# A change to a kernel

A Trainium2 kernel in raw Bass. Each change is traced through the code before it is run; then its result is given, and at the end why.

## The inputs

The reference program's inputs, by name, type and shape:

~~~text
x: float32 [8, 256, 256]
ctx_1024: float32 [8, 256, 256]
mask_BxS2_ff1: float32 [8, 256]
L0_xattn_W_Q: float32 [256, 256]
L0_xattn_b_Q: float32 [256]
L0_xattn_W_K: float32 [256, 256]
L0_xattn_b_K: float32 [256]
L0_xattn_W_V: float32 [256, 256]
L0_xattn_b_V: float32 [256]
L0_xattn_W_O: float32 [256, 256]
L0_xattn_b_O: float32 [256]
L0_ffn_gate_w: float32 [8, 256]
L0_ffn_expert_w: float32 [8, 256, 256]
L1_xattn_Wq: float32 [256, 256]
L1_xattn_bq: float32 [256]
L1_xattn_Wkv: float32 [256, 512]
L1_xattn_bkv: float32 [512]
L1_xattn_Wo: float32 [256, 256]
L1_xattn_bo: float32 [256]
L1_ffn_cn_w1: float32 [256, 256]
L1_ffn_cn_b1: float32 [256]
L1_ffn_cn_w2: float32 [256, 128]
L1_ffn_cn_b2: float32 [128]
L1_ffn_cn_w3: float32 [128, 64]
L1_ffn_cn_b3: float32 [64]
L1_ffn_cn_w4: float32 [64, 1]
L1_ffn_cn_b4: float32 [1]
L1_ffn_gc_w1: float32 [256, 128]
L1_ffn_gc_b1: float32 [128]
L1_ffn_gc_w2: float32 [128, 64]
L1_ffn_gc_b2: float32 [64]
L1_ffn_gc_w3: float32 [64, 1]
L1_ffn_gc_b3: float32 [1]
L1_ffn_adaptive_range: float32 [1]
L2_xattn_wq: float32 [256, 16]
L2_xattn_bq: float32 [16]
L2_xattn_wk: float32 [256, 16]
L2_xattn_bk: float32 [16]
L2_xattn_wv: float32 [256, 256]
L2_xattn_bv: float32 [256]
L2_xattn_wo: float32 [256, 256]
L2_xattn_bo: float32 [256]
L2_ffn_W_lin: float32 [256, 256]
L2_ffn_b_lin: float32 [256]
L2_ffn_gate_w: float32 [8, 256]
L2_ffn_left: float32 [8, 256, 4]
L2_ffn_right: float32 [8, 4, 256]
L3_xattn_Wq: float32 [256, 256]
L3_xattn_bq: float32 [256]
L3_xattn_Wk: float32 [256, 256]
L3_xattn_bk: float32 [256]
L3_xattn_Wv: float32 [256, 256]
L3_xattn_bv: float32 [256]
L3_ffn_w_gate: int32 [768, 256]
L3_ffn_w_up: int32 [768, 256]
L3_ffn_w_down: int32 [256, 768]
~~~

## The kernel

This version passes the check below. Parts that the changes do not touch are left out, as marked.

~~~python
import numpy as np
import concourse.bass as bass
from concourse import mybir
from contextlib import ExitStack
F32 = mybir.dt.float32
BF16 = mybir.dt.bfloat16
I32 = mybir.dt.int32
ALU = mybir.AluOpType
ACT = mybir.ActivationFunctionType
AX = mybir.AxisListType
P = 128
B, S, D = 8, 256, 256
LANES = 2
ITERS = B // LANES
T = S // P
KT = D // P
H, HD = 16, 16
GH = 4
ITEMS = LANES * H // GH
PARTS = 6
QPART = [0, 0, 1, 1, 0, 2]
KPART = [0, 1, 0, 1, 2, 0]
KR = PARTS * HD
KM = KR + 2
E = 8
R = 4
HID = 768
HT = HID // P
LAYERS = 8
EPS = 1e-5
OFF = -1.0e30
def cantor_mask():
    idx = np.arange(S)
    d = np.abs(idx[:, None] - idx[None, :])
    x, ok = d.copy(), np.ones_like(d, dtype=bool)
    for _ in range(7):
        ok &= x % 3 != 1
        x //= 3
    ok &= x == 0
    return ok | (d <= 64)
PACK = [
# ... lines 42 to 57 left out
COLS, CUTS = {}, [0]
# ... lines 59 to 65 left out
NCOLS = _at
CUTS.append(NCOLS)
IPACK = [("wg", KT * HID), ("wu", KT * HID), ("wd", HT * D)]
NI = sum(n for _, n in IPACK)
def program(nc, x_in, ctx_in, mask_in, pack, nomask, ipack, scratch, out):
    ctx = ExitStack()
    with ctx:
        def sb(name, shape, dt=F32):
            return ctx.enter_context(nc.sbuf_tensor(name, shape, dt))
        per = {}
        def sem(name, n=0):
            s = ctx.enter_context(nc.semaphore(name))
            per[s.name] = n
            return s
        def lane_sem(name, n):
            return [sem(f"{name}{b}", n) for b in range(LANES)]
        def nth(s, it, n):
            return it * per[s.name] + n
        w = sb("w", [P, NCOLS])
        wi = sb("wi", [P, NI])
        def W(name, *dims):
            at, p, n = COLS[name]
            v = w[0:p, at:at + n]
            return v.rearrange("p (a b) -> p a b", a=dims[0]) if dims else v
# ... lines 90 to 100 left out
        cin = [sb(f"cin{b}", [P, T, D]) for b in range(LANES)]
        mrow = [sb(f"mrow{b}", [1, S]) for b in range(LANES)]
        x = [sb(f"x{b}", [P, T, D]) for b in range(LANES)]
        xb = [sb(f"xb{b}", [P, T, D]) for b in range(LANES)]
        xh = [sb(f"xh{b}", [P, T, D]) for b in range(LANES)]
        xhT = [sb(f"xhT{b}", [P, KT, S]) for b in range(LANES)]
        ctxT = [sb(f"ctxT{b}", [P, KT, S]) for b in range(LANES)]
# ... lines 108 to 111 left out
        kf = [sb(f"kf{b}", [P, KT, S]) for b in range(LANES)]
        qf = [sb(f"qf{b}", [P, KT, S]) for b in range(LANES)]
        resid = [sb(f"resid{b}", [P, KT, S]) for b in range(LANES)]
        kparts = [sb(f"kparts{b}", [P, KT, 3, S], BF16) for b in range(LANES)]
        qparts = kparts
        KA = [sb(f"KA{b}", [KM, H, S], BF16) for b in range(LANES)]
        QA = [sb(f"QA{b}", [KM, H, S], BF16) for b in range(LANES)]
        vaug = [sb(f"vaug{b}", [P, T, H, 32]) for b in range(LANES)]
        mx = sb("mx", [P, 2, GH, T])
        mq = sb("mq", [P, 2, T, 2, GH], BF16)
        negm = sb("negm", [2 * GH, 2, S], BF16)
        PT = [sb(f"PT{i}", [P, GH, T, S]) for i in range(2)]
        OT = [sb(f"OT{i}", [P, S]) for i in range(2)]
# ... lines 125 to 149 left out
        AT = [sb(f"AT{b}", [P, KT, H]) for b in range(LANES)]
# ... lines 151 to 162 left out
        bank = [ctx.enter_context(nc.psum_tensor(f"bank{i}", [P, 512], F32)) for i in range(8)]
        dense = [[bank[4 * b + i] for i in range(4)] for b in range(LANES)]
# ... lines 165 to 167 left out
        w_in = [sem(f"w_in{n}") for n in range(len(CUTS) - 1)]
# ... lines 169 to 176 left out
        ctx_ps = lane_sem("ctx_ps", 1)
        ctx_t = lane_sem("ctx_t", 1)
# ... lines 179 to 184 left out
        x_new = lane_sem("x_new", LAYERS - 1)
        k_ps, v_ps, q_ps = (lane_sem(n, 2) for n in ("k_ps", "v_ps", "q_ps"))
        k_f, q_f, v_s = (lane_sem(n, 2) for n in ("k_f", "q_f", "v_s"))
        k_split, q_split = (lane_sem(n, 2) for n in ("k_split", "q_split"))
        k_out, q_out = (lane_sem(n, 2 * 16) for n in ("k_out", "q_out"))
# ... lines 190 to 214 left out
        third_pe, third_act, third_dve = lane_sem("third_pe", 7), lane_sem("third_act", 4), lane_sem("third_dve", 5)
        rank_pe, rank_act, rank_dve = lane_sem("rank_pe", 3), lane_sem("rank_act", 2), lane_sem("rank_dve", 2)
        last_pe, last_act, last_dve = lane_sem("last_pe", 6), lane_sem("last_act", 4), lane_sem("last_dve", 3)
# ... lines 218 to 220 left out
        DVE_LINKS, ACT_LINKS, POOL_LINKS = 0, 0, 0
# ... lines 222 to 225 left out
        MHA = {0: dict(k="wk0", bk="bk0", v="wv0", bv="bv0", q="wq0", o="wo0", bo="bo0"),
               1: dict(k="wk1", bk="bk1", v="wv1", bv="bv1", q="wq1", o="wo1", bo="bo1")}
        LANE = range(LANES)
        @block.sync
        def _(sp):
            def load(n):
                sp.dma_start(w[:, CUTS[n]:CUTS[n + 1]], pack[:, CUTS[n]:CUTS[n + 1]]).then_inc(w_in[n], 16)
# ... lines 233 to 243 left out
            def write(parts, which, out_s, split_s, b, r, m):
                sp.wait_ge(split_s[b], nth(split_s[b], r, m + 1))
                sp.dma_start(scratch[b, which].rearrange("(k p) c s -> p k c s", p=P),
                             parts[b][:, :, :, :]).then_inc(out_s[b], 16)
            def read(dst, which, part_of, out_s, rows_s, b, r, m):
                sp.wait_ge(out_s[b], nth(out_s[b], r, 16 * (m + 1)))
                for c in range(PARTS):
                    sp.dma_start(dst[b][c * HD:(c + 1) * HD, :, :],
                                 scratch[b, which, :, part_of[c], :].rearrange("(h d) s -> d h s", d=HD)
                                 ).then_inc(rows_s[b], 16)
            def keys(r, m):
                for b in LANE:
                    write(kparts, 1, k_out, k_split, b, r, m)
                for b in LANE:
                    read(KA, 1, KPART, k_out, k_rows, b, r, m)
            def queries(b, r, m):
                write(qparts, 0, q_out, q_split, b, r, m)
                read(QA, 0, QPART, q_out, q_rows, b, r, m)
# ... lines 262 to 303 left out
        def _(pool):
            chain = [0]
            per[pool_own.name] = POOL_N = 2 * LAYERS + 2 * 2
            def link(ins, it=None):
                chain[0] += 1
                ins.then_inc(pool_own, 1)
                pool.wait_ge(pool_own, chain[0] if it is None else base + it * POOL_N + chain[0])
            def norm(b, L, r, it):
                pool.wait_ge(stats[b], nth(stats[b], r, L + 1))
                link(pool.tensor_tensor(veps[b][:, :], mv[b][:, :, 1], epsm[:, :], ALU.add), it)
                pool.tensor_tensor(rstd[b][:, :], veps[b][:, :], powm[:, :], ALU.pow).then_inc(rstd_s[b], 1)
            def split_k(b, m, r, it):
                f, parts = kf, kparts
                pool.wait_ge(k_f[b], nth(k_f[b], r, m + 1))
                pool.tensor_tensor(resid[b][:, :, :], f[b][:, :, :], parts[b][:, :, 0, :], ALU.subtract)
                link(pool.tensor_tensor(parts[b][:, :, 1, :], f[b][:, :, :], parts[b][:, :, 0, :], ALU.subtract), it)
                pool.tensor_tensor(parts[b][:, :, 2, :], resid[b][:, :, :], parts[b][:, :, 1, :],
                                   ALU.subtract).then_inc(k_split[b], 1)
            def prepare(r, it=None):
                for b in LANE:
                    norm(b, 0, r, it)
                for b in LANE:
                    split_k(b, 0, r, it)
            link(pool.memset(powm[:, :], -0.5))
            link(pool.memset(epsm[:, :], EPS))
            prepare(0)
            for b in LANE:
                link(pool.memset(vaug[b][:, :, :, HD:32], 0.0))
                pool.memset(vaug[b][:, :, :, HD:HD + 1], 1.0).then_inc(ones_ready, 1)
            base = chain[0]
            for n in range(len(CUTS) - 1):
                pool.wait_ge(w_in[n], 16)
            pool.wait_ge(wi_in, 16)
            pool.tensor_scalar(wi[:, :], wi[:, :].bitcast(I32), 1.0 / 127.0, None, ALU.mult).then_inc(wi_ready, 1)
            with pool.Fori(0, ITERS) as it:
                chain[0] = 0
                def plus(b, bias, src=x):
                    for t in range(T):
                        last = pool.tensor_tensor(xb[b][:, t, :], src[b][:, t, :], W(bias), ALU.add)
                    last.then_inc(xb_s[b], 1)
# ... lines 344 to 360 left out
                        norm(b, L, it, it)
                        if bias:
                            plus(b, bias)
                prepare(it + 1, it)
                assert chain[0] == POOL_N, chain[0]
        @block.scalar
        def _(act):
            act.wait_ge(w_in[0], 16)
            def keys(b, m, r, ps):
                act.wait_ge(k_ps[b], nth(k_ps[b], r, m + 1))
                for k in range(KT):
                    act.activation(kparts[b][:, k, 0, :], ps[:, k * S:(k + 1) * S], ACT.Identity,
                                   bias=W(MHA[m]["bk"])[:, k:k + 1])
                    last = act.activation(kf[b][:, k, :], ps[:, k * S:(k + 1) * S], ACT.Identity,
                                          bias=W(MHA[m]["bk"])[:, k:k + 1])
                last.then_inc(k_f[b], 1)
            def context(b, r):
                act.wait_ge(ctx_ps[b], nth(ctx_ps[b], r, 1))
                act.copy(ctxT[b][:, :, :].rearrange("p k s -> p (k s)"), dense[b][0][:, :]).then_inc(ctx_t[b], 1)
            for b in LANE:
                context(b, 0)
            for b in LANE:
                keys(b, 0, 0, dense[b][0])
            act.wait_ge(small_ready, 1)
            with act.Fori(0, ITERS) as it:
                def evac_xhT(b, L):
                    act.wait_ge(xhT_ps[b], nth(xhT_ps[b], it, L + 1))
                    act.copy(xhT[b][:, :, :].rearrange("p k s -> p (k s)"), dense[b][0][:, :]).then_inc(xhT_s[b], 1)
                def queries(b, m):
                    act.wait_ge(q_ps[b], nth(q_ps[b], it, m + 1))
                    for k in range(KT):
                        last = act.activation(qf[b][:, k, :], dense[b][1][:, k * S:(k + 1) * S], ACT.Identity,
                                              bias=bqs[m][:, k:k + 1], scale=1.0 / HD ** 0.5)
                    last.then_inc(q_f[b], 1)
                def evac_att(b, m):
                    act.wait_ge(attT_ps[b], nth(attT_ps[b], it, m + 1))
                    act.copy(attT[b][:, :, :].rearrange("p k s -> p (k s)"), dense[b][0][:, :]).then_inc(attT_s[b], 1)
# ... lines 398 to 411 left out
                for m in range(2):
                    L = 2 * m
# ... lines 414 to 451 left out
                def glob(b, n):
                    act.wait_ge(gc_ps[b], nth(gc_ps[b], it, n))
                    if n == 1:
                        ins = act.copy(gcT[b][:, :], dense[b][3][:, 0:KT])
                    elif n == 2:
                        ins = act.activation(g1[b][:, :], dense[b][3][:, 4:5], ACT.Gelu, bias=W("gb1"))
                    elif n == 3:
                        ins = act.activation(g2[b][:, :], dense[b][3][0:64, 8:9].to_broadcast([64, P]), ACT.Gelu, bias=W("gb2"))
                    else:
                        ins = act.activation(tg[b][:, :], dense[b][3][:, 12:13], ACT.Tanh, bias=hb3[:, :], scale=0.5)
                    ins.then_inc(gc_s[b], 1)
                def turn(b, c):
                    if c == 0:
                        evac_xhT(b, 3)
                    else:
                        act.wait_ge(oT_ps[b], nth(oT_ps[b], it, c))
                        act.copy(xhT[b][:, :, :].rearrange("p k s -> p (k s)"), dense[b][0][:, :]).then_inc(oT_s[b], 1)
# ... lines 469 to 485 left out
                def last_key(b):
                    act.wait_ge(last_pe[b], nth(last_pe[b], it, 1))
                    for k in range(KT):
                        last = act.activation(kf[b][:, k, :], dense[b][3][:, k * S:(k + 1) * S], ACT.Identity,
                                              bias=W("bk3")[:, k:k + 1])
                    last.then_inc(last_act[b], 1)
# ... lines 492 to 508 left out
                for b in LANE:
                    evac_xhT(b, 4)
                    act.wait_ge(third_pe[b], nth(third_pe[b], it, 6))
                    act.activation(qh[b][:, :], dense[b][1][0:H, 0:S], ACT.Tanh, bias=hbaq[:, :], scale=0.5).then_inc(third_act[b], 1)
                for b in LANE:
                    evac_xhT(b, 5)
# ... lines 515 to 518 left out
                for b in LANE:
                    act.wait_ge(rank_pe[b], nth(rank_pe[b], it, 2))
                    act.copy(twT[b], dense[b][2][0:E * R, 0:S]).then_inc(rank_act[b], 1)
                for b in LANE:
                    evac_xhT(b, 6)
                for b in LANE:
                    act.wait_ge(last_pe[b], nth(last_pe[b], it, 3))
                    for k in range(KT):
                        last = act.activation(qf[b][:, k, :], dense[b][1][:, k * S:(k + 1) * S], ACT.Identity,
                                              bias=bqs[2][:, k:k + 1], scale=1.0 / HD ** 0.5)
                    last.then_inc(last_act[b], 1)
                for b in LANE:
                    act.wait_ge(last_dve[b], nth(last_dve[b], it, 3))
                    for t in range(T):
                        last = act.activation(att[b][:, t, :], dense[b][0][:, t * S:(t + 1) * S], ACT.Exp,
                                              bias=m1[b][:, t:t + 1], accum_out=rs[b][:, t:t + 1])
                    last.then_inc(last_act[b], 1)
                for b in LANE:
                    act.wait_ge(last_pe[b], nth(last_pe[b], it, 5))
                    act.copy(attT[b][:, :, :].rearrange("p k s -> p (k s)"), dense[b][1][:, :]).then_inc(last_act[b], 1)
                for b in LANE:
                    evac_xhT(b, 7)
                for k in range(HT):
                    for b in LANE:
                        act.wait_ge(gu_ps[b], nth(gu_ps[b], it, k + 1))
                        if k >= 2:
                            act.wait_ge(hid_s[b], nth(hid_s[b], it, k - 1))
                        act.activation(sg[b][:, k % 2, :], dense[b][1 + k % 2][:, 0:S], ACT.Silu).then_inc(silu_s[b], 1)
                    if k == 1:
                        for b in LANE:
                            context(b, it + 1)
                    if k >= 4:
                        act.wait_ge(q_out[k - 4], nth(q_out[k - 4], it, 16 * 2))
                        keys(k - 4, 0, it + 1, dense[k - 4][0])
        @block.vector
        def _(dve):
            chain = [0]
            per[dve_own.name] = DVE_N = 140
            def link(ins, it=None, part=False):
                chain[0] += 1
                ins.then_inc(dve_own, 1)
                dve.wait_ge(dve_own, chain[0] if it is None else base + it * DVE_N + chain[0])
                if part:
                    dve.memset(junk[:, :], 0.0)
            def norm(b, L, it, src=x):
                for t in range(T):
                    last = dve.bn_stats(bst[b][:, t, :], src[b][:, t, :])
                link(last, it, part=True)
                for t in range(T):
                    last = dve.bn_aggr(mv[b][:, t, :], bst[b][:, t, :])
                last.then_inc(stats[b], 1)
            def norm2(b, L, r, src=x):
                dve.wait_ge(rstd_s[b], nth(rstd_s[b], r, L + 1))
                for t in range(T):
                    last = dve.tensor_scalar(xh[b][:, t, :], src[b][:, t, :], mv[b][:, t, 0:1], rstd[b][:, t:t + 1],
                                             ALU.subtract, ALU.mult)
                last.then_inc(xh_s[b], 1)
            def prepare(r, it=None):
                for b in LANE:
                    dve.wait_ge(x_in_s[b], nth(x_in_s[b], r, 16))
                    norm(b, 0, it, xin)
                for b in LANE:
                    norm2(b, 0, r, xin)
# ... lines 582 to 584 left out
            prepare(0)
            dve.wait_ge(w_in[0], 16)
            dve.tensor_copy(identb[:, :], ident)
            for m, name in enumerate(("bq0", "bq1", "bq3")):
# ... lines 589 to 596 left out
                last = dve.tensor_copy(maskb[:, t, :], OT[t][:, :])
            last.then_inc(small_ready, 1)
            dve.wait_ge(small_ready, 1)
            base = chain[0]
            with dve.Fori(0, ITERS) as it:
                chain[0] = 0
                def update(b, L, ps, out_s, n, early, k):
                    dve.wait_ge(out_s[b], nth(out_s[b], it, n))
                    if early:
                        dve.wait_ge(xb_s[b], nth(xb_s[b], it, k))
                    src = xb if early else x
                    ins = dve.tensor_tensor(x[b][:, :, :].rearrange("p t d -> p (t d)"), ps,
                                            src[b][:, :, :].rearrange("p t d -> p (t d)"), ALU.add)
                    ins.then_inc(x_new[b], 1)
                    dve.wait_ge(x_new[b], nth(x_new[b], it, max(L, 1)))
                def values(b, m):
                    dve.wait_ge(v_ps[b], nth(v_ps[b], it, m + 1))
                    for t in range(T):
                        last = dve.tensor_tensor(
                            vaug[b][:, t, :, 0:HD],
                            dense[b][3][:, t * D:(t + 1) * D].rearrange("p (h d) -> p h d", h=H),
                            W(MHA[m]["bv"]).rearrange("p (h d) -> p h d", h=H), ALU.add)
                    last.then_inc(v_s[b], 1)
                def split(b, f, parts, s):
                    link(dve.tensor_copy(parts[b][:, :, 0, :], f[b][:, :, :]), it)
                    link(dve.tensor_tensor(f[b][:, :, :], f[b][:, :, :], parts[b][:, :, 0, :], ALU.subtract), it)
                    link(dve.tensor_copy(parts[b][:, :, 1, :], f[b][:, :, :]), it)
                    dve.tensor_tensor(parts[b][:, :, 2, :], f[b][:, :, :], parts[b][:, :, 1, :], ALU.subtract).then_inc(s[b], 1)
                def split_q(b, m):
                    dve.wait_ge(q_f[b], nth(q_f[b], it, m + 1))
                    dve.wait_ge(k_out[b], nth(k_out[b], it, 16 * (m + 1)))
                    split(b, qf, qparts, q_split)
                def choose(b):
                    dve.wait_ge(gate_ps[b], nth(gate_ps[b], it, 1))
                    v = dense[b][1][:, 0:T * E].rearrange("p (t e) -> p t e", t=T)
                    link(dve.tensor_reduce(m1[b][:, :], v, AX.X, ALU.max), it)
                    for t in range(T):
                        last = dve.scalar_tensor_tensor(r1[b][:, t, :], v[:, t, :], m1[b][:, t:t + 1], W("desc"),
                                                        ALU.is_equal, ALU.mult)
                    link(last, it)
                    link(dve.tensor_reduce(m2[b][:, :], r1[b][:, :, :], AX.X, ALU.max), it)
                    for t in range(T):
                        last = dve.tensor_scalar(one[b][:, t, :], r1[b][:, t, :], m2[b][:, t:t + 1], None, ALU.is_equal)
                    last.then_inc(one_s[b], 1)
# ... lines 641 to 671 left out
                for b in LANE:
# ... lines 673 to 675 left out
                    dve.tensor_copy(drep[b][:, :].rearrange("h (g d) -> h g d", d=HD),
                                    dg[b][:, :].unsqueeze(1).to_broadcast([H, P // HD, HD])).then_inc(third_dve[b], 1)
                for b in LANE:
                    dve.wait_ge(third_pe[b], nth(third_pe[b], it, 4))
                    dve.tensor_tensor(sx[b][:, :, :], dense[b][3][:, 0:H].unsqueeze(1).to_broadcast([P, KT, H]),
                                      W("pick", KT), ALU.mult).then_inc(third_dve[b], 1)
                for b in LANE:
                    values(b, 0)
                for m in range(2):
                    L = 2 * m
                    for s in range(ITEMS + 5):
# ... lines 687 to 718 left out
                    if m == 0:
# ... lines 720 to 727 left out
                        for n in range(T * 4):
                            experts(1, n)
                            if n == 0:
                                norm2(0, 2, it)
                                dve.wait_ge(w_in[3], 16)
                                values(0, 1)
                            if n == 5:
                                split_q(0, 1)
                        norm(1, 2, it)
                        values(1, 1)
                        norm2(1, 2, it)
                    else:
                        norm2(1, 3, it)
# ... lines 741 to 759 left out
                def third_query(b):
                    dve.wait_ge(third_act[b], nth(third_act[b], it, 4))
                    dve.tensor_scalar(qh[b][:, :], qh[b][:, :], 0.5, 0.5, ALU.mult, ALU.add).then_inc(third_dve[b], 1)
                def last_value(b):
                    dve.wait_ge(last_pe[b], nth(last_pe[b], it, 2))
                    for t in range(T):
                        last = dve.tensor_tensor(v3[b][:, t, :], dense[b][3][:, t * D:(t + 1) * D], W("bv3"), ALU.add)
                    last.then_inc(last_dve[b], 1)
                def logits(b):
                    dve.wait_ge(rank_pe[b], nth(rank_pe[b], it, 1))
                    v = dense[b][1][:, 0:T * 40].rearrange("p (t e) -> p t e", t=T)
                    link(dve.tensor_copy(sc[b][:, :, :], v), it)
                    link(dve.tensor_reduce(m2[b][:, :], sc[b][:, :, 0:E], AX.X, ALU.max), it)
                    dve.tensor_scalar(m1[b][:, :], m2[b][:, :], -1.0, None, ALU.mult).then_inc(rank_dve[b], 1)
# ... lines 774 to 827 left out
                for b in LANE:
                    dve.wait_ge(m_in_s[b], nth(m_in_s[b], it, 16))
                    dve.tensor_scalar(mrow[b][:, :], mrow[b][:, :], -1.0, 10000.0, ALU.add, ALU.mult).then_inc(last_dve[b], 1)
                for b in LANE:
                    dve.wait_ge(last_pe[b], nth(last_pe[b], it, 4))
                    link(dve.tensor_reduce(m2[b][:, :], dense[b][0][:, :].rearrange("p (t s) -> p t s", t=T), AX.X, ALU.max), it)
                    dve.tensor_scalar(m1[b][:, :], m2[b][:, :], -1.0, None, ALU.mult).then_inc(last_dve[b], 1)
                for b in LANE:
                    dve.wait_ge(last_act[b], nth(last_act[b], it, 3))
                    link(dve.reciprocal(m2[b][:, :], rs[b][:, :]), it)
                    dve.wait_ge(last_pe[b], nth(last_pe[b], it, 6))
                    for t in range(T):
                        last = dve.scalar_tensor_tensor(x[b][:, t, :], dense[b][3][:, t * D:(t + 1) * D], m2[b][:, t:t + 1],
                                                        x[b][:, t, :], ALU.mult, ALU.add)
                    last.then_inc(x_new[b], 1)
                    dve.wait_ge(x_new[b], nth(x_new[b], it, 6))
                    norm(b, 7, it)
                for b in LANE:
                    norm2(b, 7, it)
                for k in range(HT):
                    for b in LANE:
                        dve.wait_ge(silu_s[b], nth(silu_s[b], it, k + 1))
# ... lines 850 to 857 left out
        def _(pe):
            pe.wait_ge(w_in[0], 16)
            def project_T(ps, name, src, rows=KT):
                for k in range(rows):
                    for kk in range(KT):
                        last = pe.matmul(ps[:, k * S:(k + 1) * S], W(name, KT)[:, kk, k * P:(k + 1) * P],
                                         src[:, kk, :], start=(kk == 0), stop=(kk == KT - 1))
                return last
            def project(ps, name, src):
                for t in range(T):
                    for kk in range(KT):
                        last = pe.matmul(ps[:, t * D:(t + 1) * D], src[:, kk, t * P:(t + 1) * P],
                                         W(name, KT)[:, kk, :], start=(kk == 0), stop=(kk == KT - 1))
                return last
            def transpose_all(ps, src):
                for k in range(KT):
                    for t in range(T):
                        last = pe.transpose(ps[:, k * S + t * P:k * S + (t + 1) * P], src[:, t, k * P:(k + 1) * P], ident)
                return last
            def context(b, r):
                pe.wait_ge(c_in_s[b], nth(c_in_s[b], r, 16))
                transpose_all(dense[b][0], cin[b]).then_inc(ctx_ps[b], 1)
            def keys(b, r):
                pe.wait_ge(ctx_t[b], nth(ctx_t[b], r, 1))
                project_T(dense[b][0], "wk0", ctxT[b]).then_inc(k_ps[b], 1)
            for b in LANE:
                context(b, 0)
            for b in LANE:
                keys(b, 0)
            with pe.Fori(0, ITERS) as it:
                def norm(b, L):
                    pe.wait_ge(xh_s[b], nth(xh_s[b], it, L + 1))
                    transpose_all(dense[b][0], xh[b]).then_inc(xhT_ps[b], 1)
                def queries(b, m):
                    pe.wait_ge(xhT_s[b], nth(xhT_s[b], it, 2 * m + 1))
                    project_T(dense[b][1], MHA[m]["q"], xhT[b]).then_inc(q_ps[b], 1)
                def turn_att(b, m):
                    pe.wait_ge(att_s, nth(att_s, it, m * ITEMS + (b + 1) * ITEMS // LANES))
                    transpose_all(dense[b][0], att[b]).then_inc(attT_ps[b], 1)
                def att_out(b, m):
                    pe.wait_ge(attT_s[b], nth(attT_s[b], it, m + 1))
                    project(dense[b][1], MHA[m]["o"], attT[b]).then_inc(o_ps[b], 1)
                def gate(b):
                    pe.wait_ge(xhT_s[b], nth(xhT_s[b], it, 2))
                    for t in range(T):
                        for kk in range(KT):
                            last = pe.matmul(dense[b][1][:, t * E:(t + 1) * E], xhT[b][:, kk, t * P:(t + 1) * P],
                                             W("gate0", KT)[:, kk, :], start=(kk == 0), stop=(kk == KT - 1))
                    last.then_inc(gate_ps[b], 1)
                def experts(b, n):
                    t, i = n // 4, n % 4
                    if n >= 2:
                        pe.wait_ge(ex_used[b], nth(ex_used[b], it, n - 1))
                    for kk in range(KT):
                        last = pe.matmul(dense[b][2 + i % 2][:, :], xhT[b][:, kk, t * P:(t + 1) * P],
                                         W("exp0", KT)[:, kk, i * 512:(i + 1) * 512],
                                         start=(kk == 0), stop=(kk == KT - 1))
                    last.then_inc(ex_ps[b], 1)
                for b in LANE:
                    pe.wait_ge(ctx_t[b], nth(ctx_t[b], it, 1))
                    for t in range(T):
                        for kk in range(KT):
                            last = pe.matmul(dense[b][2][:, t * H:(t + 1) * H], ctxT[b][:, kk, t * P:(t + 1) * P],
                                             W("ak", KT)[:, kk, :], start=(kk == 0), stop=(kk == KT - 1))
                    last.then_inc(third_pe[b], 1)
                for b in LANE:
                    pe.wait_ge(k_f[b], nth(k_f[b], it, 1))
                    norm(b, 0)
                pe.wait_ge(w_in[1], 16)
                pe.wait_ge(small_ready, 1)
                pe.wait_ge(ones_ready, LANES)
# ... lines 929 to 951 left out
                        last = pe.matmul(dense[b][3][0:H, 0:D], sx[b][:, kk, :], W("ao", KT)[:, kk, :],
                                         start=(kk == 0), stop=(kk == KT - 1))
                    last.then_inc(third_pe[b], 1)
                for b in LANE:
                    pe.wait_ge(third_act[b], nth(third_act[b], it, 3))
                    project(dense[b][3], "wv0", ctxT[b]).then_inc(v_ps[b], 1)
                for m in range(2):
                    L = 2 * m
                    for s in range(ITEMS + 5):
                        j = m * ITEMS + s
                        for h in range(GH):
                            if s < ITEMS:
                                b, g = item[s]
                                hh = g * GH + h
                                if g == 0 and h == 0:
                                    pe.wait_ge(k_rows[b], nth(k_rows[b], it, 16 * PARTS * (m + 1)))
                                    pe.wait_ge(q_rows[b], nth(q_rows[b], it, 16 * PARTS * (m + 1)))
                                    if s == 0:
                                        for bb in LANE:
                                            pe.wait_ge(v_s[bb], nth(v_s[bb], it, m + 1))
                                if GH * j + h >= 3:
                                    pe.wait_ge(max_s, nth(max_s, it, GH * j + h - 2))
                                ps = s_bank[(GH * j + h) % 3]
                                for t in range(T):
# ... lines 976 to 1081 left out
                def turn(b, c):
                    if c:
                        pe.wait_ge(o_new[b], nth(o_new[b], it, c))
                        transpose_all(dense[b][0], (o2 if c == 1 else xh)[b]).then_inc(oT_ps[b], 1)
                    elif b == 1:
                        norm(1, 3)
# ... lines 1088 to 1115 left out
                def last_key(b):
                    pe.wait_ge(gc_s[b], nth(gc_s[b], it, 4))
                    project_T(dense[b][3], "wk3", ctxT[b]).then_inc(last_pe[b], 1)
                def last_value(b):
                    pe.wait_ge(last_act[b], nth(last_act[b], it, 1))
                    project(dense[b][3], "wv3", ctxT[b]).then_inc(last_pe[b], 1)
                def third_query(b):
                    norm(b, 4)
                    pe.wait_ge(xhT_s[b], nth(xhT_s[b], it, 5))
                    for kk in range(KT):
                        last = pe.matmul(dense[b][1][0:H, 0:S], W("aq", KT)[:, kk, :], xhT[b][:, kk, :],
                                         start=(kk == 0), stop=(kk == KT - 1))
                    last.then_inc(third_pe[b], 1)
                def third_out(b):
                    pe.wait_ge(third_dve[b], nth(third_dve[b], it, 5))
                    pe.wait_ge(third_act[b], nth(third_act[b], it, 3))
                    for t in range(T):
                        last = pe.matmul(dense[b][0][:, t * D:(t + 1) * D], qh[b][:, t * P:(t + 1) * P], mm[b][:, :],
                                         start=True, stop=True)
                    last.then_inc(third_pe[b], 1)
                def logits(b):
                    pe.wait_ge(xhT_s[b], nth(xhT_s[b], it, 6))
                    for t in range(T):
                        for kk in range(KT):
                            last = pe.matmul(dense[b][1][:, t * 40:(t + 1) * 40], xhT[b][:, kk, t * P:(t + 1) * P],
                                             W("gl", KT)[:, kk, :], start=(kk == 0), stop=(kk == KT - 1))
                    last.then_inc(rank_pe[b], 1)
                def linear(b):
                    pe.wait_ge(last_dve[b], nth(last_dve[b], it, 1))
                    for t in range(T):
                        for kk in range(KT):
                            pe.matmul(dense[b][3 - 3 * t][:, 0:D], xhT[b][:, kk, t * P:(t + 1) * P], W("lin", KT)[:, kk, :],
                                      start=(kk == 0), stop=False)
                def turn_low_rank(b):
                    pe.wait_ge(rank_dve[b], nth(rank_dve[b], it, 2))
                    for t in range(T):
                        last = pe.transpose(dense[b][2][0:E * R, t * P:(t + 1) * P], tw[b][:, t, :], ident)
                    last.then_inc(rank_pe[b], 1)
                def low_rank(b):
                    pe.wait_ge(rank_act[b], nth(rank_act[b], it, 2))
                    for t in range(T):
                        last = pe.matmul(dense[b][3 - 3 * t][:, 0:D], twT[b][:, t * P:(t + 1) * P], W("right"),
                                         start=False, stop=True)
                    last.then_inc(rank_pe[b], 1)
# ... lines 1160 to 1189 left out
                low_rank(0)
                turn_low_rank(1)
                low_rank(1)
                for b in LANE:
                    norm(b, 6)
                for b in LANE:
                    pe.wait_ge(xhT_s[b], nth(xhT_s[b], it, 7))
                    project_T(dense[b][1], "wq3", xhT[b]).then_inc(last_pe[b], 1)
                for b in LANE:
                    pe.wait_ge(last_act[b], nth(last_act[b], it, 1))
                    pe.wait_ge(last_act[b], nth(last_act[b], it, 2))
                    pe.wait_ge(last_dve[b], nth(last_dve[b], it, 2))
                    for t in range(T):
                        ps = dense[b][0][:, t * S:(t + 1) * S]
                        for kk in range(KT):
                            pe.matmul(ps, qf[b][:, kk, t * P:(t + 1) * P], kf[b][:, kk, :], start=(kk == 0), stop=False)
                        last = pe.matmul(ps, W("ones")[0:1, :], mrow[b][:, :], start=False, stop=True)
                    last.then_inc(last_pe[b], 1)
                for b in LANE:
                    pe.wait_ge(last_act[b], nth(last_act[b], it, 3))
                    transpose_all(dense[b][1], att[b]).then_inc(last_pe[b], 1)
                for b in LANE:
                    pe.wait_ge(last_act[b], nth(last_act[b], it, 4))
                    pe.wait_ge(last_dve[b], nth(last_dve[b], it, 1))
                    for t in range(T):
                        for kk in range(T):
                            last = pe.matmul(dense[b][3][:, t * D:(t + 1) * D], attT[b][:, kk, t * P:(t + 1) * P],
                                             v3[b][:, kk, :], start=(kk == 0), stop=(kk == T - 1))
                    last.then_inc(last_pe[b], 1)
                for b in LANE:
                    norm(b, 7)
                for b in LANE:
                    pe.wait_ge(xhT_s[b], nth(xhT_s[b], it, 8))
# ... lines 1223 to 1226 left out
                for k in range(HT):
# ... lines 1228 to 1232 left out
                                last = pe.matmul(dense[b][1 + k % 2][:, i * S:(i + 1) * S], ww[:, kk, k * P:(k + 1) * P],
                                                 xhT[b][:, kk, :], start=(kk == 0), stop=(kk == KT - 1))
                        last.then_inc(gu_ps[b], 1)
                    if k == 1:
                        for b in LANE:
                            context(b, it + 1)
                    if k == 3:
                        for b in LANE:
                            keys(b, it + 1)
                for b in LANE:
                    pe.wait_ge(hid_s[b], nth(hid_s[b], it, HT))
                    for t in range(T):
# ... lines 1245 to 1248 left out
def tiles(a):
    k, n = a.shape
    return a.reshape(k // P, P, n).transpose(1, 0, 2).reshape(P, -1)
def column(v):
    return v.reshape(-1, P).T
def everywhere(v):
    return np.broadcast_to(v.reshape(1, -1), (P, v.size))
def packed(a):
    wkv, bkv = a["L1_xattn_Wkv"], a["L1_xattn_bkv"]
    heads = np.arange(D) // HD
    parts = {
        "ident": np.eye(P, dtype=np.float32),
        "wk0": tiles(a["L0_xattn_W_K"]), "bk0": column(a["L0_xattn_b_K"]),
        "wv0": tiles(a["L0_xattn_W_V"]), "bv0": everywhere(a["L0_xattn_b_V"]),
# ... lines 1263 to 1278 left out
        "bak": np.tile(everywhere(a["L2_xattn_bk"]), (1, T)), "av": tiles(a["L2_xattn_wv"]),
# ... lines 1280 to 1296 left out
def kernel(**inputs):
# ... lines 1298 to 1310 left out
    aps = [nc.dram_tensor(n, v.shape, mybir.dt.from_np(v.dtype), kind="ExternalInput").ap() for n, v in arrays.items()]
    scratch = nc.dram_tensor("scratch", (LANES, 2, D, 3, S), BF16).ap()
    out = nc.dram_tensor("out", (B, S, D), F32, kind="ExternalOutput").ap()
# ... lines 1314 to 1317 left out
~~~

## The check

Each version is built for the chip and then run in the instruction-level simulator with its race detector on. The run must end, and the outputs must be finite and agree with the reference within bounds. A version can fail by a data race, a semaphore race, a deadlock, NaN or inf, wrong values, a read of memory that it has not written, or a refusal by the build. The simulator fills memory that was never written with NaN and refuses most reads of bytes that still belong to an earlier tile.

## Change 1, to the kernel above

~~~diff
--- before.py
+++ after.py
@@ -116,6 +116,7 @@
         qparts = kparts
         KA = [sb(f"KA{b}", [KM, H, S], BF16) for b in range(LANES)]
         QA = [sb(f"QA{b}", [KM, H, S], BF16) for b in range(LANES)]
+        k_of = (xb, kf)
         vaug = [sb(f"vaug{b}", [P, T, H, 32]) for b in range(LANES)]
         mx = sb("mx", [P, 2, GH, T])
         mq = sb("mq", [P, 2, T, 2, GH], BF16)
@@ -313,20 +314,20 @@
                 link(pool.tensor_tensor(veps[b][:, :], mv[b][:, :, 1], epsm[:, :], ALU.add), it)
                 pool.tensor_tensor(rstd[b][:, :], veps[b][:, :], powm[:, :], ALU.pow).then_inc(rstd_s[b], 1)
             def split_k(b, m, r, it):
-                f, parts = kf, kparts
+                f, parts = k_of[m], kparts
                 pool.wait_ge(k_f[b], nth(k_f[b], r, m + 1))
-                pool.tensor_tensor(resid[b][:, :, :], f[b][:, :, :], parts[b][:, :, 0, :], ALU.subtract)
-                link(pool.tensor_tensor(parts[b][:, :, 1, :], f[b][:, :, :], parts[b][:, :, 0, :], ALU.subtract), it)
-                pool.tensor_tensor(parts[b][:, :, 2, :], resid[b][:, :, :], parts[b][:, :, 1, :],
+                pool.tensor_tensor(parts[b][:, :, 1, :], f[b][:, :, :], parts[b][:, :, 0, :], ALU.subtract)
+                link(pool.tensor_tensor(f[b][:, :, :], f[b][:, :, :], parts[b][:, :, 0, :], ALU.subtract), it)
+                pool.tensor_tensor(parts[b][:, :, 2, :], f[b][:, :, :], parts[b][:, :, 1, :],
                                    ALU.subtract).then_inc(k_split[b], 1)
             def prepare(r, it=None):
                 for b in LANE:
                     norm(b, 0, r, it)
-                for b in LANE:
-                    split_k(b, 0, r, it)
             link(pool.memset(powm[:, :], -0.5))
             link(pool.memset(epsm[:, :], EPS))
             prepare(0)
+            for b in LANE:
+                split_k(b, 0, 0, None)
             for b in LANE:
                 link(pool.memset(vaug[b][:, :, :, HD:32], 0.0))
                 pool.memset(vaug[b][:, :, :, HD:HD + 1], 1.0).then_inc(ones_ready, 1)
@@ -361,6 +362,9 @@
                         norm(b, L, it, it)
                         if bias:
                             plus(b, bias)
+                    if L == 6:
+                        for b in LANE:
+                            split_k(b, 0, it + 1, it)
                 prepare(it + 1, it)
                 assert chain[0] == POOL_N, chain[0]
         @block.scalar
@@ -371,16 +375,16 @@
                 for k in range(KT):
                     act.activation(kparts[b][:, k, 0, :], ps[:, k * S:(k + 1) * S], ACT.Identity,
                                    bias=W(MHA[m]["bk"])[:, k:k + 1])
-                    last = act.activation(kf[b][:, k, :], ps[:, k * S:(k + 1) * S], ACT.Identity,
+                    last = act.activation(k_of[m][b][:, k, :], ps[:, k * S:(k + 1) * S], ACT.Identity,
                                           bias=W(MHA[m]["bk"])[:, k:k + 1])
                 last.then_inc(k_f[b], 1)
             def context(b, r):
                 act.wait_ge(ctx_ps[b], nth(ctx_ps[b], r, 1))
-                act.copy(ctxT[b][:, :, :].rearrange("p k s -> p (k s)"), dense[b][0][:, :]).then_inc(ctx_t[b], 1)
+                act.copy(ctxT[b][:, :, :].rearrange("p k s -> p (k s)"), dense[b][2][:, :]).then_inc(ctx_t[b], 1)
             for b in LANE:
                 context(b, 0)
             for b in LANE:
-                keys(b, 0, 0, dense[b][0])
+                keys(b, 0, 0, dense[b][2])
             act.wait_ge(small_ready, 1)
             with act.Fori(0, ITERS) as it:
                 def evac_xhT(b, L):
@@ -519,23 +523,36 @@
                 for b in LANE:
                     act.wait_ge(rank_pe[b], nth(rank_pe[b], it, 2))
                     act.copy(twT[b], dense[b][2][0:E * R, 0:S]).then_inc(rank_act[b], 1)
-                for b in LANE:
+                def last_query(b):
                     evac_xhT(b, 6)
-                for b in LANE:
                     act.wait_ge(last_pe[b], nth(last_pe[b], it, 3))
                     for k in range(KT):
                         last = act.activation(qf[b][:, k, :], dense[b][1][:, k * S:(k + 1) * S], ACT.Identity,
                                               bias=bqs[2][:, k:k + 1], scale=1.0 / HD ** 0.5)
                     last.then_inc(last_act[b], 1)
-                for b in LANE:
+                def last_exp(b):
                     act.wait_ge(last_dve[b], nth(last_dve[b], it, 3))
                     for t in range(T):
                         last = act.activation(att[b][:, t, :], dense[b][0][:, t * S:(t + 1) * S], ACT.Exp,
                                               bias=m1[b][:, t:t + 1], accum_out=rs[b][:, t:t + 1])
                     last.then_inc(last_act[b], 1)
-                for b in LANE:
+                def last_turn(b):
                     act.wait_ge(last_pe[b], nth(last_pe[b], it, 5))
                     act.copy(attT[b][:, :, :].rearrange("p k s -> p (k s)"), dense[b][1][:, :]).then_inc(last_act[b], 1)
+                def next_keys(b):
+                    act.wait_ge(q_out[b], nth(q_out[b], it, 16 * 2))
+                    act.wait_ge(x_new[b], nth(x_new[b], it, 5))
+                    keys(b, 0, it + 1, dense[b][2])
+                for b in LANE:
+                    context(b, it + 1)
+                last_query(0)
+                next_keys(0)
+                last_query(1)
+                last_exp(0)
+                next_keys(1)
+                last_exp(1)
+                last_turn(0)
+                last_turn(1)
                 for b in LANE:
                     evac_xhT(b, 7)
                 for k in range(HT):
@@ -544,12 +561,6 @@
                         if k >= 2:
                             act.wait_ge(hid_s[b], nth(hid_s[b], it, k - 1))
                         act.activation(sg[b][:, k % 2, :], dense[b][1 + k % 2][:, 0:S], ACT.Silu).then_inc(silu_s[b], 1)
-                    if k == 1:
-                        for b in LANE:
-                            context(b, it + 1)
-                    if k >= 4:
-                        act.wait_ge(q_out[k - 4], nth(q_out[k - 4], it, 16 * 2))
-                        keys(k - 4, 0, it + 1, dense[k - 4][0])
         @block.vector
         def _(dve):
             chain = [0]
@@ -573,6 +584,14 @@
                     last = dve.tensor_scalar(xh[b][:, t, :], src[b][:, t, :], mv[b][:, t, 0:1], rstd[b][:, t:t + 1],
                                              ALU.subtract, ALU.mult)
                 last.then_inc(xh_s[b], 1)
+            def values(b, m, r):
+                dve.wait_ge(v_ps[b], nth(v_ps[b], r, m + 1))
+                ps = dense[b][2 + m]
+                for t in range(T):
+                    last = dve.tensor_tensor(
+                        vaug[b][:, t, :, 0:HD], ps[:, t * D:(t + 1) * D].rearrange("p (h d) -> p h d", h=H),
+                        W(MHA[m]["bv"]).rearrange("p (h d) -> p h d", h=H), ALU.add)
+                last.then_inc(v_s[b], 1)
             def prepare(r, it=None):
                 for b in LANE:
                     dve.wait_ge(x_in_s[b], nth(x_in_s[b], r, 16))
@@ -597,6 +616,9 @@
                 last = dve.tensor_copy(maskb[:, t, :], OT[t][:, :])
             last.then_inc(small_ready, 1)
             dve.wait_ge(small_ready, 1)
+            dve.wait_ge(w_in[1], 16)
+            for b in LANE:
+                values(b, 0, 0)
             base = chain[0]
             with dve.Fori(0, ITERS) as it:
                 chain[0] = 0
@@ -609,14 +631,6 @@
                                             src[b][:, :, :].rearrange("p t d -> p (t d)"), ALU.add)
                     ins.then_inc(x_new[b], 1)
                     dve.wait_ge(x_new[b], nth(x_new[b], it, max(L, 1)))
-                def values(b, m):
-                    dve.wait_ge(v_ps[b], nth(v_ps[b], it, m + 1))
-                    for t in range(T):
-                        last = dve.tensor_tensor(
-                            vaug[b][:, t, :, 0:HD],
-                            dense[b][3][:, t * D:(t + 1) * D].rearrange("p (h d) -> p h d", h=H),
-                            W(MHA[m]["bv"]).rearrange("p (h d) -> p h d", h=H), ALU.add)
-                    last.then_inc(v_s[b], 1)
                 def split(b, f, parts, s):
                     link(dve.tensor_copy(parts[b][:, :, 0, :], f[b][:, :, :]), it)
                     link(dve.tensor_tensor(f[b][:, :, :], f[b][:, :, :], parts[b][:, :, 0, :], ALU.subtract), it)
@@ -679,8 +693,6 @@
                     dve.wait_ge(third_pe[b], nth(third_pe[b], it, 4))
                     dve.tensor_tensor(sx[b][:, :, :], dense[b][3][:, 0:H].unsqueeze(1).to_broadcast([P, KT, H]),
                                       W("pick", KT), ALU.mult).then_inc(third_dve[b], 1)
-                for b in LANE:
-                    values(b, 0)
                 for m in range(2):
                     L = 2 * m
                     for s in range(ITEMS + 5):
@@ -730,11 +742,11 @@
                             if n == 0:
                                 norm2(0, 2, it)
                                 dve.wait_ge(w_in[3], 16)
-                                values(0, 1)
+                                values(0, 1, it)
                             if n == 5:
                                 split_q(0, 1)
                         norm(1, 2, it)
-                        values(1, 1)
+                        values(1, 1, it)
                         norm2(1, 2, it)
                     else:
                         norm2(1, 3, it)
@@ -832,7 +844,7 @@
                     dve.wait_ge(last_pe[b], nth(last_pe[b], it, 4))
                     link(dve.tensor_reduce(m2[b][:, :], dense[b][0][:, :].rearrange("p (t s) -> p t s", t=T), AX.X, ALU.max), it)
                     dve.tensor_scalar(m1[b][:, :], m2[b][:, :], -1.0, None, ALU.mult).then_inc(last_dve[b], 1)
-                for b in LANE:
+                def last_update(b):
                     dve.wait_ge(last_act[b], nth(last_act[b], it, 3))
                     link(dve.reciprocal(m2[b][:, :], rs[b][:, :]), it)
                     dve.wait_ge(last_pe[b], nth(last_pe[b], it, 6))
@@ -842,8 +854,12 @@
                     last.then_inc(x_new[b], 1)
                     dve.wait_ge(x_new[b], nth(x_new[b], it, 6))
                     norm(b, 7, it)
-                for b in LANE:
-                    norm2(b, 7, it)
+                values(0, 0, it + 1)
+                last_update(0)
+                values(1, 0, it + 1)
+                norm2(0, 7, it)
+                last_update(1)
+                norm2(1, 7, it)
                 for k in range(HT):
                     for b in LANE:
                         dve.wait_ge(silu_s[b], nth(silu_s[b], it, k + 1))
@@ -876,14 +892,20 @@
                 return last
             def context(b, r):
                 pe.wait_ge(c_in_s[b], nth(c_in_s[b], r, 16))
-                transpose_all(dense[b][0], cin[b]).then_inc(ctx_ps[b], 1)
+                transpose_all(dense[b][2], cin[b]).then_inc(ctx_ps[b], 1)
             def keys(b, r):
                 pe.wait_ge(ctx_t[b], nth(ctx_t[b], r, 1))
-                project_T(dense[b][0], "wk0", ctxT[b]).then_inc(k_ps[b], 1)
+                project_T(dense[b][2], "wk0", ctxT[b]).then_inc(k_ps[b], 1)
+            def values(b, r):
+                pe.wait_ge(k_f[b], nth(k_f[b], r, 1))
+                project(dense[b][2], "wv0", ctxT[b]).then_inc(v_ps[b], 1)
             for b in LANE:
                 context(b, 0)
             for b in LANE:
                 keys(b, 0)
+            pe.wait_ge(w_in[1], 16)
+            for b in LANE:
+                values(b, 0)
             with pe.Fori(0, ITERS) as it:
                 def norm(b, L):
                     pe.wait_ge(xh_s[b], nth(xh_s[b], it, L + 1))
@@ -914,14 +936,13 @@
                                          start=(kk == 0), stop=(kk == KT - 1))
                     last.then_inc(ex_ps[b], 1)
                 for b in LANE:
-                    pe.wait_ge(ctx_t[b], nth(ctx_t[b], it, 1))
+                    pe.wait_ge(v_s[b], nth(v_s[b], it, 1))
                     for t in range(T):
                         for kk in range(KT):
                             last = pe.matmul(dense[b][2][:, t * H:(t + 1) * H], ctxT[b][:, kk, t * P:(t + 1) * P],
                                              W("ak", KT)[:, kk, :], start=(kk == 0), stop=(kk == KT - 1))
                     last.then_inc(third_pe[b], 1)
                 for b in LANE:
-                    pe.wait_ge(k_f[b], nth(k_f[b], it, 1))
                     norm(b, 0)
                 pe.wait_ge(w_in[1], 16)
                 pe.wait_ge(small_ready, 1)
@@ -952,9 +973,6 @@
                         last = pe.matmul(dense[b][3][0:H, 0:D], sx[b][:, kk, :], W("ao", KT)[:, kk, :],
                                          start=(kk == 0), stop=(kk == KT - 1))
                     last.then_inc(third_pe[b], 1)
-                for b in LANE:
-                    pe.wait_ge(third_act[b], nth(third_act[b], it, 3))
-                    project(dense[b][3], "wv0", ctxT[b]).then_inc(v_ps[b], 1)
                 for m in range(2):
                     L = 2 * m
                     for s in range(ITEMS + 5):
@@ -969,6 +987,7 @@
                                     if s == 0:
                                         for bb in LANE:
                                             pe.wait_ge(v_s[bb], nth(v_s[bb], it, m + 1))
+                                            pe.wait_ge(third_act[bb], nth(third_act[bb], it, 3))
                                 if GH * j + h >= 3:
                                     pe.wait_ge(max_s, nth(max_s, it, GH * j + h - 2))
                                 ps = s_bank[(GH * j + h) % 3]
@@ -1190,13 +1209,10 @@
                 low_rank(0)
                 turn_low_rank(1)
                 low_rank(1)
-                for b in LANE:
-                    norm(b, 6)
-                for b in LANE:
+                def last_query(b):
                     pe.wait_ge(xhT_s[b], nth(xhT_s[b], it, 7))
                     project_T(dense[b][1], "wq3", xhT[b]).then_inc(last_pe[b], 1)
-                for b in LANE:
-                    pe.wait_ge(last_act[b], nth(last_act[b], it, 1))
+                def last_scores(b):
                     pe.wait_ge(last_act[b], nth(last_act[b], it, 2))
                     pe.wait_ge(last_dve[b], nth(last_dve[b], it, 2))
                     for t in range(T):
@@ -1205,17 +1221,32 @@
                             pe.matmul(ps, qf[b][:, kk, t * P:(t + 1) * P], kf[b][:, kk, :], start=(kk == 0), stop=False)
                         last = pe.matmul(ps, W("ones")[0:1, :], mrow[b][:, :], start=False, stop=True)
                     last.then_inc(last_pe[b], 1)
-                for b in LANE:
+                def last_turn(b):
                     pe.wait_ge(last_act[b], nth(last_act[b], it, 3))
                     transpose_all(dense[b][1], att[b]).then_inc(last_pe[b], 1)
-                for b in LANE:
+                def last_out(b):
                     pe.wait_ge(last_act[b], nth(last_act[b], it, 4))
-                    pe.wait_ge(last_dve[b], nth(last_dve[b], it, 1))
                     for t in range(T):
                         for kk in range(T):
                             last = pe.matmul(dense[b][3][:, t * D:(t + 1) * D], attT[b][:, kk, t * P:(t + 1) * P],
                                              v3[b][:, kk, :], start=(kk == 0), stop=(kk == T - 1))
                     last.then_inc(last_pe[b], 1)
+                for b in LANE:
+                    context(b, it + 1)
+                norm(0, 6)
+                last_query(0)
+                keys(0, it + 1)
+                norm(1, 6)
+                last_scores(0)
+                last_query(1)
+                keys(1, it + 1)
+                last_scores(1)
+                last_turn(0)
+                values(0, it + 1)
+                last_out(0)
+                last_turn(1)
+                values(1, it + 1)
+                last_out(1)
                 for b in LANE:
                     norm(b, 7)
                 for b in LANE:
@@ -1233,12 +1264,6 @@
                                 last = pe.matmul(dense[b][1 + k % 2][:, i * S:(i + 1) * S], ww[:, kk, k * P:(k + 1) * P],
                                                  xhT[b][:, kk, :], start=(kk == 0), stop=(kk == KT - 1))
                         last.then_inc(gu_ps[b], 1)
-                    if k == 1:
-                        for b in LANE:
-                            context(b, it + 1)
-                    if k == 3:
-                        for b in LANE:
-                            keys(b, it + 1)
                 for b in LANE:
                     pe.wait_ge(hid_s[b], nth(hid_s[b], it, HT))
                     for t in range(T):
~~~

### Trace

1. The diff, hunk by hunk.
- `k_of = (xb, kf)`: an alias, no space.
- Pool `split_k`: f is xb for m=0 and kf for m=1, subtracted in place; resid is dropped.
- Pool `prepare` loses split_k; the prologue calls it directly, and the loop calls it at `L == 6` for it+1.
- ACT `keys` writes `k_of[m]`; context and first keys read dense[b][2].
- ACT tail: context and keys for it+1 move from FFN to layer 6, interleaved by lane.
- DVE `values` gains r, reads `dense[b][2 + m]`, and runs for m=0 in the prologue and at layer 6.
- PE: context, keys and values use dense[b][2]; the ak matmul waits on v_s; the k_f wait before `norm(b, 0)` goes; the third_act 3 wait moves to s==0.
- PE layer 6 is split by lane; the FFN hooks go.

2. Is the new split right? op1 writes parts1 = f − parts0 (bf16), op2 writes f = f − parts0 (fp32), op3 writes parts2 = f − parts1. That equals the old resid form. Shapes: xb is [P,2,256], as kf. op2 overwrites what op1 reads, without a wait. The Trainium skill (GPSIMD Engine Reference) says each core starts instruction N+1 only on finishing its own share of N; both ops cover the same partitions, so by that page a core does not overwrite its own unread elements, which does not say how the race detector judges the overwrite. op3 reads op1's and op2's outputs after `link` waits on op2; every core passes op1 before op2, so op1 is finished too.

3. Do the Pool links still count? Loop: norms 8 layers × 2 lanes = 16, plus split_k 2 for m=1 and 2 for m=0, giving 20. `POOL_N = 2 * LAYERS + 2 * 2` is 20. The prologue total is unchanged: 2 memsets, 2 norms, 2 splits, 2 vaug memsets. `base` holds.

4. Prologue on the machine. PE context writes dense[b][2]; ACT copies it and raises ctx_t to 1; PE keys waits for that, then rewrites the bank; ACT keys evacuates to kparts and xb, k_f = 1. PE values waits `k_f` 1 and rewrites it again; DVE values waits v_ps 1, writes vaug columns 0:16, v_s = 1. Pool's vaug memsets touch columns 16:32 only. Added waits `w_in[1]` stand on PE and DVE; which chunk holds wv0 and bv0 is in the left-out PACK. ACT's wait on small_ready is met before DVE enters values. No cycle.

5. Loop entry. PE waits `v_s` nth(it,1): 2·0+1 = 1 at it=0, 3 at it=1. Its increments are prologue 1, m=1 in it=0 gives 2, layer 6 gives 3. So the ak matmul writes dense[b][2] after DVE has read it. Does `norm(b, 0)` need the removed k_f wait? Keys no longer sit in dense[b][0]; that bank's last printed reader is ACT `evac_xhT(b, 7)`, and PE waited xhT_s 8 before gate/up. The down projection's bank is left out.

6. The third_act 3 wait used to guard dense[b][3] before the values project. That project is gone, and the wait now stands at s==0 for both lanes beside v_s, before the scores of that item are written. The ACT work behind it precedes the attention loop, in left-out lines.

7. Layer 6, PSUM. dense[b][2] holds the low-rank transpose; ACT copies it to twT, rank_act 2, and PE `low_rank(b)` waits that before context. So the context write is safe. ctxT is overwritten by ACT after ctx_ps; the earlier PE readers (last_key, last_value among them) are ahead in PE order, and matmuls complete in program order by the Trainium skill's tensor engine page, so they have finished.

8. Cycle check over PE, ACT, DVE at layer 6.
- PE: ctx0, ctx1, norm0, query0, keys0, norm1, scores0, query1, keys1, scores1, turn0, values0, out0, turn1, values1, out1.
- ACT: ctx0, ctx1, query0, next_keys0, query1, exp0, next_keys1, exp1, turn0, turn1.
- next_keys0 needs PE keys0, which needs ctx_t. ACT query1 needs norm1 and then PE query1, which sits behind scores0; that needs last_act 2 and mrow, both ready. exp0 needs last_dve 3 from scores0. exp1 needs scores1. PE values0 needs k_f from next_keys0, done. out0 needs ACT turn0, after exp1, whose scores precede. DVE: values0, update0, values1, norm2(0), update1, norm2(1); values1 needs PE values1, which needs exp1 and k_f of lane 1, not DVE's later work. No cycle.

9. Semaphore orders per lane: last_act 1 key, 2 query, 3 exp, 4 turn; last_pe 3 query, 4 scores, 5 turn, 6 out. The removed wait on last_act 1 is covered by 2; last_dve 1 in last_out by 2 in last_scores.

10. Pool at L==6 blocks until k_f of both lanes for it+1; DVE `norm2(0,7)` waits on Pool's layer 7 norm behind it. next_keys1 needs neither DVE norm2 nor Pool's layer 7, so this closes.

11. Is xb free when ACT writes it? `next_keys` waits x_new nth(it,5). `update` waits max(L,1), and last_update waits 6 for layer 6, so 5 fits layer 5's update, the last reader of xb seen. last_update reads x itself. Whether Pool's left-out table has a bias for layer 6 cannot be read; such a plus would have no printed consumer. A layer 0 or 7 plus follows split_k in Pool order. kparts: `q_out` 32 waits out the earlier store.

12. kf: scores read last_key's kf; next keys go to xb, so moving them up does not spoil kf. Without the alias this would clash.

13. FFN bank 2. gate/up k=1 writes dense[b][2]. PE has waited xhT_s 8, from ACT, from xh_s 8, from DVE norm2(b,7), which follows both values calls in DVE's FIFO. DVE's values read is therefore over. vaug's earlier readers, the attention of m=1, ended layers before.

14. Early context needs the c_in load of it+1 before layer 6 ends. SP's loop is left out; if it issued that load behind a later event, it would hang. Nothing printed shows that.

15. Weighing: no printed line fails. The riskiest access is ACT writing keys of it+1 into xb during layer 6; `act.wait_ge(x_new[b], nth(x_new[b], it, 5))` closes it. The leftover doubt is SP's load order and the hidden bias table. The forecast is a pass.

Verdict before the run: it passes the check (chance of passing: 75 in 100).

### Result

The version passed the check.

## Why change 1 passed

A near version failed with a data race:

~~~text
PsumBankConflict: PSUM bank conflict (core 0): PE WRITE(bank7) and the earlier Activation READ(bank7) both use PSUM bank 7, partitions 0-31, and nothing orders them: the earlier instruction is Activation instruction #24 and engine PE is only synchronized with Activation instructions through #22.
Prior Instruction I-625 : ACT TensorCopy wait:S[third_pe1]>=R[Activation_tmp_620] out=[dt.float32@mm1_set:[[256, 16], [1, 256]]] in=[dt.float32@bank7_set:[[512, 16], [1, 256]]]  update:S[third_act1]++1
[cut]
~~~

From that version to this one:

~~~diff
--- before.py
+++ after.py
@@ -988,4 +988,5 @@
                                         for bb in LANE:
                                             pe.wait_ge(v_s[bb], nth(v_s[bb], it, m + 1))
+                                            pe.wait_ge(third_act[bb], nth(third_act[bb], it, 3))
                                 if GH * j + h >= 3:
                                     pe.wait_ge(max_s, nth(max_s, it, GH * j + h - 2))
~~~

The easiest place to break was `dense[1][3]`, which is bank 7 (4·1 + 3). ACT copies it into `mm1` under `third_act`. In the old kernel PE waited for `third_act` 3 immediately before `project(dense[b][3], "wv0", ctxT[b])`. Every attention instruction came later in PE order, so that wait covered them too.

The change moves the values projection to `dense[b][2]` and deletes the block that held the wait. The remaining `v_s` wait cannot stand in for it: for m=0 its count now comes from the prologue or the previous iteration, before this iteration's copy.

The near version shows the gap. PE's write of bank7 meets the earlier ACT read, instruction #24, while PE is synchronized only through #22. The read covers 16 partitions and the message names partitions 0-31. The reader is I-625, which updates `third_act1`. The PE write is cut from the message; it is likely in the attention loop.

The single line that differs, `pe.wait_ge(third_act[bb], nth(third_act[bb], it, 3))`, stands at s == 0 for both lanes and orders PE behind that copy. The deciding rule comes from the message: an unordered PE write and ACT read of one PSUM bank in the same partitions conflict. The Trainium skill's PSUM page calls this a hardware error on the chip; not run there.

The trace in hindsight. The forecast was right. Step 6 reached the line that decides the case, but closed it on left-out ACT work and did not note that `v_s` no longer implies `third_act` 3. Step 15 ranked the write into `xb` as riskiest, and no run tests that wait alone. Steps 5, 6, 11 and 14 rested partly on left-out lines. The pass settles for the simulator the doubts about the down projection's bank, a hidden layer-6 bias and the load order on SP.

To carry over. When a block that held a wait moves to another PSUM bank, check which later writes of the old bank relied on that wait, and whether the semaphores still awaited are now satisfied by earlier work.
